# A change to a kernel

A Trainium2 kernel in raw Bass. Each change is traced through the code before it is run; then its result is given, and at the end why.

## The inputs

From the reference program:

~~~python
kernel_name = 'mk_adj_preln_d2_adj_64_d6db37'
_drawn_inputs = setup_inputs
def setup_inputs(seed: int = 0):
    np.random.seed(seed)
    _w = jnp.asarray
    def _rec_inputs():
        import jax
        import jax.numpy as jnp
        _gk = jax.random.key(seed)
        x = -0.0005207 + 1.001 * jax.random.normal(jax.random.fold_in(_gk, 1), (16, 1024, 64), jnp.float32)
        _w = (1.0 + jnp.arange(1024, dtype=jnp.float32)) ** -0.5
        _w = _w / _w.mean()
        _pij = jnp.clip(0.00390625 * _w[:, None] * _w[None, :], 0.0, 1.0)
        _a = jax.random.uniform(jax.random.fold_in(_gk, 2), (16, 1024, 1024)) < _pij
        _a = jnp.logical_or(_a, jnp.eye(1024, dtype=bool))
        _af = _a.astype(jnp.float32)
        _af = _af * jax.random.uniform(jax.random.fold_in(_gk, 3), (16, 1024, 1024), jnp.float32, 0.05, 1)
        adj = _af
        _nm = jnp.ones((16, 1024), dtype=bool)
        nodemask = _nm
        return x, adj, nodemask
    x, adj, nodemask = _rec_inputs()
    def _L0_gnn_setup():
        import jax, jax.numpy as jnp
        import numpy as np
        key = jax.random.key(seed)
        k1, k2 = jax.random.split(key)
        B, N, D = (8, 4096, 64)
        x = jax.random.normal(k1, (B, N, D), dtype=jnp.float32)
        A = jax.random.uniform(k2, (B, N, N), dtype=jnp.float32)
        return {'x': x, 'A': A}
    _L0_gnn_all = _L0_gnn_setup()
    _L0_gnn_in = {k: v for k, v in _L0_gnn_all.items() if k in ()}
    del _L0_gnn_all
    def _L1_gnn_setup():
        import jax, jax.numpy as jnp
        import numpy as np
        B, N, C, H = (8, 512, 64, 128)
        T, K = (10, 2)
        TAUS = (0.25, 0.5, 0.75)
        WTS = (0.25, 0.5, 0.25)
        EPS_GIN = 0.0
        AVG_DEG = 32.0
        key = jax.random.key(seed)
        ks = jax.random.split(key, 6)
        x = jax.random.normal(ks[0], (B, N, C), jnp.float32)
        u = jax.random.uniform(ks[1], (B, N, N))
        a = u < AVG_DEG / N
        adj = jnp.maximum(a, jnp.swapaxes(a, 1, 2)).astype(jnp.float32)
        mask = jax.random.bernoulli(ks[2], 0.9, (B, N))
        W1 = jax.random.normal(ks[3], (C, H), jnp.float32) / np.float32(np.sqrt(C))
        b1 = jnp.zeros((H,), jnp.float32)
        W2 = jax.random.normal(ks[4], (H, C), jnp.float32) / np.float32(np.sqrt(H))
        b2 = jnp.zeros((C,), jnp.float32)
        return {'x': x, 'adj': adj, 'mask': mask, 'W1': W1, 'b1': b1, 'W2': W2, 'b2': b2}
    _L1_gnn_all = _L1_gnn_setup()
    _L1_gnn_in = {k: v for k, v in _L1_gnn_all.items() if k in ('W1', 'b1', 'W2', 'b2', )}
    del _L1_gnn_all
    return {
        "x": x,
        "adj": adj,
        "nodemask": nodemask,
        "L1_gnn_W1": _L1_gnn_in["W1"],
        "L1_gnn_b1": _L1_gnn_in["b1"],
        "L1_gnn_W2": _L1_gnn_in["W2"],
        "L1_gnn_b2": _L1_gnn_in["b2"],
    }
def setup_inputs(seed=0):
    import zlib
    import numpy as np
    out = dict(_drawn_inputs(seed))
    spreads = {'L1_gnn_b1': (0.0, 0.1), 'L1_gnn_b2': (0.0, 0.1)}
    factors = {}
    for name, (base, spread) in spreads.items():
        noise = np.random.default_rng([zlib.crc32(name.encode()), seed]).standard_normal(out[name].shape)
        drawn = base * np.exp(spread * noise) if base else spread * noise
        out[name] = jnp.asarray(drawn.astype(out[name].dtype))
    for name, factor in factors.items():
        out[name] = (out[name] * factor).astype(out[name].dtype)
    return out
~~~

## The kernel

This version passes the check below. Parts that the changes do not touch are left out, as marked.

~~~python
import itertools
from collections import Counter
from contextlib import ExitStack
import concourse.bass as bass
from concourse import mybir
ALU = mybir.AluOpType
ACT = mybir.ActivationFunctionType
F32 = mybir.dt.float32
F16 = mybir.dt.float16
I32 = mybir.dt.int32
AX = mybir.AxisListType.X
B, N, C, H = 16, 1024, 64, 128
P = 128
T = N // P
NP = B // 2
TAUS = (0.25, 0.5, 0.75)
WTS = (0.25, 0.5, 0.25)
HSCALE = 4096.0
BIG = 1.0e9
NOMATCH = 9999.0
COLS = 512
CLAG, HEAD = 1, 10
ROW = N + 2 * C + 2 * C + 8
R_H1, R_X1, R_NV, R_NB, R_DST, R_MK = N, N + 2 * C, N + 4 * C, N + 4 * C + 2, N + 4 * C + 4, N + 4 * C + 6
FEAT = ROW - R_X1
BLOCKS = {"b2a": (1, 512, 256), "b2b": (0, 768, 256), "hub": (1, 0, 128), "b1": (0, 128, 384)}
LANES1 = [384, 384, 384, 384, 360, 208, 112, 48]
LANES2 = [512, 512, 352, 160]
CHUNKS = (
    [[("b2a", 1, 1, 256), ("b2a", 2, 1, 256)], [("b2a", 3, 1, 160), ("b2b", 1, 1, 256), ("b2b", 2, 1, 96)]]
    + [[("hub", d, 1, 128) for d in range(d0, min(d0 + 4, 16))] for d0 in (1, 5, 9, 13)]
    + [[("hub", 16, 16, 32)], [("hub", 32, 32, 8), ("hub", 64, 64, 2)]]
    + [[("b1", d, 1, LANES1[d])] for d in range(1, 5)] + [[("b1", d, 1, LANES1[d]) for d in range(5, 8)]])
OF = {"b2": [0, 1], "hub": list(range(2, 8)), "b1": list(range(8, 13))}
HUB_LANES = 184
HUB_LISTS = [(0, 56, 128), (16, 12, 32), (32, 46, 8), (48, 2, 8), (64, 54, 2), (80, 10, 2), (96, 44, 2), (112, 0, 2)]
HUB_PARTS = [(32, 96, 16), (8, 24, 32), (2, 6, 64), (0, 2, 128)]
IOTAS = {16: 0, 32: 512, 64: 768}
NETS = {
    "b1": [[(0, 1), (2, 3)], [(4, 5), (6, 7)], [(0, 2), (1, 3)], [(4, 6), (5, 7)], [(1, 2), (5, 6)],
# ... lines 41 to 43 left out
LANES = {"b1": LANES1, "b2": LANES2}
RANK0 = {"b1": 128, "b2": 512, "hub": 0}
COEFS = {
# ... lines 47 to 50 left out
CF_ID, CF_BIASQ, CF_WQ, CF_EPS, CF_LOW, CF_KEY, CF_DST, CF_CAP, CF_N = 0, 128, 131, 134, 135, 136, 144, 152, 160
(CH_ID, CH_2K, CH_4K, CH_ONE, CH_512, CH_OFF, CH_SEL) = range(7)
def merge_stages(n):
    p = 1
    while p < n:
        k = p
        while k >= 1:
            yield p, k
            k //= 2
        p *= 2
def stage_views(x, p, k):
    if k == p:
        v = x.rearrange("q (b h p) n -> q b h (p n)", h=2, p=p)
        return v[:, :, 0, :], v[:, :, 1, :], None
    c = 2 * p // k
    v = x.rearrange("q (b c k) n -> q b c (k n)", c=c, k=k)
    return v[:, :, 1:c - 1:2, :], v[:, :, 2:c:2, :], v[:, :, 0:c:c - 1, :]
HUB_STAGES = [(16, p, k) for p, k in merge_stages(16)]
# ... lines 69 to 71 left out
    def __init__(self):
        self.steps, self.nth, self.count = [], {}, Counter()
        self.bank, self.uses = {}, Counter()
        self.m_left = []
    def do(self, kind, *args):
        self.nth[kind, *args] = self.count[kind]
        self.count[kind] += 1
        self.steps.append((kind, *args))
    def use(self, ring, *key):
        self.bank[ring, *key] = self.uses[ring]
        self.uses[ring] += 1
def plan():
    pl = Plan()
    do, use = pl.do, pl.use
    def pause(n):
        for _ in range(n):
            yield
    def first_layer(g, b):
        results, counts = [], []
        for t in range(T):
            do("adj", g, b, t)
            counts.append(t)
            if len(counts) > CLAG:
                do("cnt", g, b, counts.pop(0))
            if results:
                do("res", g, b, results.pop())
            for hf in range(2):
                yield
                do("msg", g, b, t, hf)
            if t % 4 == 3:
                results.append(t - 3)
            yield
        do("res", g, b, results.pop())
        while counts:
            do("cnt", g, b, counts.pop(0))
        yield
    def number(g, b):
        do("thin", g, b)
        for t in range(T):
            do("abs", g, b, t)
            if t == 1:
                do("n1", g, b)
            if t == 5:
                do("hi", g, b)
            if t >= 2:
                do("rem", g, b, t - 2)
                yield
        do("dg", g, b)
        do("rem", g, b, T - 2)
        do("rem", g, b, T - 1)
        for ch in range(2):
            use("T", "key", g, b, ch)
        do("key", g, b)
        yield
        do("lo", g, b)
        yield
        for k in range(T):
            for ch in range(2):
                use("T", "sc", g, b, k, ch)
                do("sc", g, b, k, ch)
            do("cn", g, b, k)
            if k >= 1:
                do("sca", g, b, k - 1)
            yield
        do("sca", g, b, T - 1)
        do("ldf", g, b)
        yield
    def prepare(g):
        do("n0", g)
        yield
        for b in range(2):
            yield from first_layer(g, b)
            yield from number(g, b)
        do("lx", g + 1) if g + 1 < NP else None
        yield
    def fill(g, blk):
        _, r0, width = BLOCKS[blk]
        for rt in range(r0 // P, (r0 + width) // P):
            for b in range(2):
                do("ldr", g, b, rt)
        for rt in range(r0 // P, (r0 + width) // P):
            for b in range(2):
                use("T", "pos", g, b, rt)
                do("pos", g, b, rt)
                use("T", "turn", g, b, rt)
                do("turn", g, b, rt)
                yield
    def coefficients(g):
        for b in range(2):
            do("dgv", g, b)
            for ch in range(2):
                use("T", "nvr", g, b, ch)
                do("nvr", g, b, ch)
            yield
        for ch in range(2):
            use("T", "flg", g, ch)
            do("flg", g, ch)
        for b in range(2):
            for ch in range(2):
                do("co", g, b, ch)
                yield
        do("any", g)
    def gather(g, blk):
        to_mul, to_copy = [], []
        for c in OF[blk]:
            use("G", g, c)
            for half in range(2):
                do("gd", g, c, half)
                if to_copy:
                    copy(to_copy.pop())
                if to_mul:
                    do("gm", *to_mul[0])
                    to_copy.append(to_mul.pop())
                to_mul.append((g, c, half))
                yield
        if to_copy:
            copy(to_copy.pop())
        do("gm", *to_mul[0])
        copy(to_mul[0])
    def copy(a):
        if a[-1]:
            do("gc", *a[:2])
    def compare(g, blk):
        for i in range(len(NETS[blk])):
            do("cmp", g, blk, i)
            if i == len(NETS[blk]) - 4:
                rows(g, blk, 0)
            yield
    def rows(g, blk, i):
        use("S", g, blk, i)
        do("cr", g, blk, i)
    def weigh(g, blk):
        n = len(COEFS[blk])
        if blk == "hub":
            rows(g, blk, 0)
        for i in range(n):
            if i + 1 < n:
                rows(g, blk, i + 1)
            do("wm", g, blk, i)
            yield
        if blk == "hub":
            do("red", g)
        else:
            pl.m_left.append(("wz", pl.count["wz"]))
            yield
        do("wz", g, blk)
        yield
    def sort_hub(g, i0, i1):
        if i0 == 0:
            do("slf", g)
        for i in range(i0, i1):
            do("bat", g, i)
            yield
    def finish(g):
        do("ov", g)
        yield
        for ch in range(2):
            for b in range(2):
                use("T", "f1", g, b, ch)
                do("f1", g, b, ch)
            use("T", "f2", g, ch)
            do("f2", g, ch)
            yield
        for ch in range(2):
            pl.m_left.append(("mk", pl.count["mk"]))
            do("yt", g, ch)
            yield
            do("mk", g, ch)
            yield
        for b in range(2):
            do("out", g, b)
    def mix(*gens):
        total = max(n for n, _ in gens)
        done = [0] * len(gens)
        for i in range(total):
            for j, (n, gen) in enumerate(gens):
                while done[j] * total < (i + 1) * n:
                    next(gen, None)
                    done[j] += 1
            yield
        for _, gen in gens:
            yield from gen
    def chain(*gens):
        for gen in gens:
            yield from gen
    def run(gen):
        for _ in gen:
            pass
    do("start")
    do("lx", 0)
    run(prepare(0))
    run(fill(0, "b2a"))
    run(fill(0, "b2b"))
    tail = iter(())
    for g in range(NP):
        early = chain(
            mix((4, gather(g, "b2")), (10, tail)),
            fill(g, "hub"),
            mix((12, gather(g, "hub")),
                (10, chain(coefficients(g), compare(g, "b2"), fill(g, "b1"), weigh(g, "b2")))),
            mix((10, gather(g, "b1")), (14, sort_hub(g, 0, HEAD))),
        )
        late = chain(sort_hub(g, HEAD, len(HUB_STAGES)), compare(g, "b1"), weigh(g, "b1"), weigh(g, "hub"))
        work = chain(early, late)
        if g + 1 < NP:
            run(mix((100, work), (90, chain(prepare(g + 1), fill(g + 1, "b2a"), fill(g + 1, "b2b")))))
        else:
            run(work)
        tail = finish(g)
    run(tail)
    return pl
class Once:
    def __init__(self, e):
        self.e, self.had = e, {}
    def wait_ge(self, sem, value):
        if self.had.get(id(sem), 0) < value:
            self.e.wait_ge(sem, value)
            self.had[id(sem)] = value
class Tally:
    def __init__(self):
        self.n = 0
    def up(self):
        self.n += 1
        return 1
def program(nc, x_d, adj_d, adjt_d, mask_d, w1_d, b1_d, w2_d, b2_d, cf_d, ch_d, ci_d, cr_d, row_d, h1_d, out_d):
    with ExitStack() as ctx:
        def sb(name, shape, dt=F32):
            return ctx.enter_context(nc.sbuf_tensor(name, shape, dt))
        def sem(name):
            return ctx.enter_context(nc.semaphore(name))
        psT = ctx.enter_context(nc.psum_tensor("psT", [P, 2, 512], F32))
        ps = {k: ctx.enter_context(nc.psum_tensor("ps" + k, [P, 512], F32)) for k in ("L", "S0", "S1", "G0", "G1", "M")}
        X = sb("X", [P, 2, T, C])
        H0A = sb("H0A", [P, 2 * T, C + 1])
        XC = sb("XC", [P, 2 * T, C])
        HL = sb("HL", [P, 2, 3, T, C], F16)
        ADJ = sb("ADJ", [P, 2, N])
        ADJT = sb("ADJT", [P, 2, 4, P])
        NEI = sb("NEI", [P, T, N + 2], F16)
        RM = sb("RM", [P, T, N], F16)
        VR = sb("VR", [P, T, ROW], F16)
        RR = sb("RR", [P, 2, R_X1], F16)
        FR = sb("FR", [P, 4, T, FEAT], F16)
        POS = [sb("POSA", [P, 2, T, 384], F16), sb("POSB", [P, 2, T, 256], F16)]
        OHB = sb("OHB", [P, 2, 2, 4 * COLS], F16)
        HUB = sb("HUB", [P, 2 * 16 * HUB_LANES])
        WA = {"b1": sb("W8", [P, 10, 384]), "b2": sb("W4", [P, 5, 512])}
        Z = sb("Z", [P, 2, N])
        COEF = sb("COEF", [P, 2, N], F16)
        RQ = sb("RQ", [P, 2, 512], F16)
        HID = sb("HID", [P, 2, 512])
        DG = sb("DG", [P, T, P], F16)
        ROWS = sb("ROWS", [P, N], F16)
        ANY = sb("ANY", [1, NP])
        CF = sb("CF", [P, CF_N])
        CH = sb("CH", [P, 7, P], F16)
        CI = sb("CI", [P, 896], F16)
# ... lines 329 to 332 left out
        MK = sb("MK", [P, B * T], F16)
        ST = sb("ST", [P, 6, 2 * T])
        SK = sb("SK", [P, 8, T])
        RS = sb("RS", [P, T])
        IDX = sb("IDX", [P, 2, T], I32)
        FLC = sb("FLC", [P, 2, T], F16)
        FB = sb("FB", [P, 5])
        MARK = sb("MARK", [P, 1])
        idf = CF[:, CF_ID:CF_ID + P]
        idh = CH[:, CH_ID, :]
        MU8 = HID[:, 1, 0:P // 4].bitcast(mybir.dt.uint8)
        RED = HUB[:, 2 * 16 * HUB_LANES - P:2 * 16 * HUB_LANES]
        fl_row, id_row = ROWS[0:1, :], ROWS[32:33, :]
        hb = [HUB[:, 16 * HUB_LANES * i:16 * HUB_LANES * (i + 1)] for i in range(2)]
        def feat(v, at, w=1):
            return v[:, :, at:at + 2 * w].bitcast(F32)
        d_const, d_x, d_sca, d_feat, d_h1 = (sem(n) for n in ("d_const", "d_x", "d_sca", "d_feat", "d_h1"))
        d_adj, d_adjt, d_row, d_out = (
            [sem(f"{n}{i}") for i in range(2)] for n in ("d_adj", "d_adjt", "d_row", "d_out"))
        CONST = 11 * 16
        t_full, p_msg, p_gm, p_cr, p_ws, p_yt, p_mask = (
            sem(n) for n in ("t_full", "p_msg", "p_gm", "p_cr", "p_ws", "p_yt", "p_mask"))
        t_empty, g_empty, a_sd, a_sign, a_nei, a_rank, a_abs, a_hi, a_cn, a_cq, a_slf, a_ov, a_in = (
            sem(n) for n in ("t_empty", "g_empty", "a_sd", "a_sign", "a_nei", "a_rank", "a_abs", "a_hi", "a_cn", "a_cq",
                             "a_slf", "a_ov", "a_in"))
# ... lines 358 to 365 left out
        nth, bank, steps = pl.nth, pl.bank, pl.steps
        def t_use(*key):
            return bank["T", *key]
        def t_bank(u):
            return psT[:, u % 2, :]
        def count_before(kind, step):
            return sum(1 for s in steps[:steps.index(step)] if s[0] == kind)
        GATHERED = {(g, blk): 1 + max(nth["gm", g, c, 1] for c in OF[blk]) for g in range(NP) for blk in OF}
        ROWED = {g: 1 + max(nth[s] for s in steps if s[0] == "cr" and s[1] == g) for g in range(NP)}
        SUMMED = {(s[1], s[2]): 1 + i for i, s in enumerate(s for s in steps if s[0] == "wz" and s[2] != "hub")}
        WZED = {g: 1 + max(nth["wz", g, blk] for blk in OF) for g in range(NP)}
        FLAGS = 2 * 16
        def m_left(u):
            kind, k = pl.m_left[u]
            return {"wz": v_wz, "mk": v_fa}[kind], k + 1
        def positions(g, blk, half):
            _, r0, width = BLOCKS[blk]
            return max(t_use("turn", g, b, rt) for b in range(2) for rt in range(r0 // P, (r0 + width) // P)) + 1
        def turned(g, blk):
            return positions(g, blk, 0)
        def sync(e):
            w = Once(e)
            for kind, *a in steps:
                if kind == "start":
                    for dst, src in (
# ... lines 391 to 395 left out
                            (MU8, mask_d.rearrange("b (t p) -> (b t) p", p=P))):
                        e.dma_start(dst, src).then_inc(d_const, 16)
                elif kind == "lx":
                    g, = a
                    if g:
                        w.wait_ge(o_x1, 4 * g)
                    for i in range(2):
                        e.dma_start(X[:, i], x_d[2 * g + i].rearrange("(t p) c -> p t c", p=P)).then_inc(d_x, 16)
                elif kind == "adj":
                    g, b, t = a
                    n = nth["adj", g, b, t]
                    if n >= 2:
                        w.wait_ge(a_sign, n - 1)
                    e.dma_start(ADJ[:, n % 2, :], adj_d[2 * g + b, t * P:t * P + P, :]).then_inc(d_adj[n % 2], 16)
                    for hf in range(2):
                        if n:
                            w.wait_ge(p_msg, 2 * n + hf - 1)
                        e.dma_start(ADJT[:, hf], adjt_d[2 * g + b, t, :, 4 * hf:4 * hf + 4]).then_inc(d_adjt[hf], 16)
                elif kind == "lo":
                    g, b = a
                    w.wait_ge(v_h1, 2 * g + b + 1)
                    e.dma_start(h1_d[2 * g + b].rearrange("(t p) c -> p t c", p=P), feat(VR, R_H1, C)).then_inc(d_h1, 16)
                elif kind == "ldf":
                    g, b = a
                    w.wait_ge(d_sca, 128 * (2 * g + b + 1))
                    if g >= 2:
                        w.wait_ge(d_out[g % 2], 256 * (g // 2))
                    n0 = (2 * g + b) * N
                    e.dma_start(FR[:, (2 * g + b) % 4].bitcast(I32), row_d[n0:n0 + N, R_X1 // 2:ROW // 2].rearrange("(t p) f -> p t f", p=P)
                                ).then_inc(d_feat, 16)
                elif kind == "ldr":
                    g, b, rt = a
                    n = nth["ldr", g, b, rt]
                    w.wait_ge(d_sca, 128 * (2 * g + b + 1))
                    if n >= 2:
                        w.wait_ge(t_full, t_use("turn", *filled[n - 2]) + 1)
                    n0 = (2 * g + b) * N + rt * P
                    e.dma_start(RR[:, n % 2].bitcast(I32), row_d[n0:n0 + P, 0:R_X1 // 2]).then_inc(d_row[n % 2], 16)
            w.wait_ge(d_out[0], 128 * NP)
            w.wait_ge(d_out[1], 128 * NP)
            w.wait_ge(d_h1, 16 * B)
        filled = [tuple(s[1:]) for s in steps if s[0] == "ldr"]
        def tensor(e):
            w = Once(e)
            m_use = 0
            def t_free(*key):
                u = t_use(*key)
                if u >= 2:
                    w.wait_ge(t_empty, u - 1)
                return t_bank(u)
            def messages(g, b, t, hf):
                w.wait_ge(d_adjt[hf], 16 * (nth["adj", g, b, t] + 1))
                w.wait_ge(v_h0, g + 1)
                if t % 4 == 0 and hf == 0:
# ... lines 450 to 455 left out
            def keys(g, b):
                w.wait_ge(v_dg, 2 * g + b + 1)
                for ch in range(2):
                    o = t_free("key", g, b, ch)
                    for j in range(4):
                        e.matmul(o[:, j * P:j * P + P], CH[:, CH_512, :], DG[:, 4 * ch + j, :], start=(j == 0),
                                 stop=False, skip_group_check=True)
                    e.matmul(o, CH[32:33, CH_ONE, :], id_row[:, 512 * ch:512 * ch + 512], start=False, stop=True,
                             skip_group_check=True).then_inc(t_full, 1)
# ... lines 465 to 478 left out
            def positions_up(g, b, rt):
                n = nth["ldr", g, b, rt]
                w.wait_ge(d_row[n % 2], 16 * (n // 2 + 1))
                o = t_free("pos", g, b, rt).bitcast(F16)
                for k in range(T):
                    m = e.transpose(o[:, k * P:k * P + P], RR[:, n % 2, k * P:k * P + P], idh)
                m.then_inc(t_full, 1)
            def turn(g, b, rt):
                n = nth["ldr", g, b, rt]
                o = t_free("turn", g, b, rt)
                h1 = RR[:, n % 2, R_H1:R_H1 + 2 * C].bitcast(F32)
                e.matmul(o[C * b:C * b + C, 0:P], h1, idf, start=True, stop=True).then_inc(t_full, 1)
            def valid_rows(g, b, ch):
                w.wait_ge(v_dgv, 2 * g + b + 1)
                o = t_free("nvr", g, b, ch)
                for j in range(4):
                    m = e.matmul(o[:, j * P:j * P + P], CH[:, CH_ONE, :], DG[:, 4 * ch + j, :], start=(j == 0),
                                 stop=(j == 3), skip_group_check=True)
                m.then_inc(t_full, 1)
            def flags(g, ch):
                w.wait_ge(o_flag, 2 * (g + 1))
                o = t_free("flg", g, ch)
                for j in range(4):
                    for b in range(2):
                        m = e.matmul(o[0:32, j * P:j * P + P], FLC[:, b, 4 * ch + j:4 * ch + j + 1].to_broadcast([P, 32]),
                                     idh, start=(j == 0 and b == 0), stop=(j == 3 and b == 1), skip_group_check=True)
                m.then_inc(t_full, 1)
            def gather(g, c, half):
                u, n = bank["G", g, c], nth["gd", g, c, half]
                bk, cols = ps[f"G{u % 2}"], sum(nd * nn for _, _, nd, nn in CHUNKS[c])
                w.wait_ge(v_oh, n + 1)
                w.wait_ge(v_lo, 2 * (g + 1))
                if half == 0 and u >= 2:
                    w.wait_ge(g_empty, u - 1)
                for kk in range(4):
                    k = 4 * half + kk
                    for part in range(2):
                        for b in range(2):
                            m = e.matmul(bk[C * b:C * b + C, 0:cols], HL[:, part, (2 * g + b) % 3, k, :],
                                         OHB[:, n % 2, b, kk * cols:kk * cols + cols],
                                         start=(k == 0 and part == 0), stop=(k == T - 1 and part == 1),
                                         skip_group_check=True)
                m.then_inc(p_gm, 1)
# ... lines 522 to 563 left out
            def first_product(g, b, ch):
                w.wait_ge(v_ov, g + 1)
                o = t_free("f1", g, b, ch)
                e.matmul(o, W1[C * b:C * b + C, :], Z[C * b:C * b + C, g % 2, 512 * ch:512 * ch + 512], start=True,
                         stop=True).then_inc(t_full, 1)
            def second_product(g, ch):
                o = t_free("f2", g, ch)
                for b in range(2):
                    w.wait_ge(t_empty, t_use("f1", g, b, ch) + 1)
                    m = e.matmul(o[C * b:C * b + C, :], W2[:, :], HID[:, b, :], start=True, stop=True,
                                 skip_group_check=True)
                m.then_inc(t_full, 1)
            def turn_back(g, ch):
                w.wait_ge(t_empty, t_use("f2", g, ch) + 1)
                if m_use:
                    w.wait_ge(*m_left(m_use - 1))
                for j in range(4):
                    at = 512 * ch + j * P
                    m = e.transpose(ps["M"][:, j * P:j * P + P], Z[:, g % 2, at:at + P], idf)
                m.then_inc(p_yt, 1)
# ... lines 584 to 617 left out
        MOVES, FINAL = {}, {}
        for blk, spares in (("b1", 3), ("b2", 2)):
# ... lines 620 to 633 left out
        def scalar(e):
            w, own = Once(e), Tally()
            def deviation(n):
                w.wait_ge(v_var, n + 1)
                e.activation(ST[:, 3, :], ST[:, 2, :], ACT.Sqrt, bias=CF[:, CF_EPS:CF_EPS + 1],
                             scale=1.0 / C).then_inc(a_sd, 1)
# ... lines 640 to 650 left out
            def distance(g, b, t):
                w.wait_ge(o_thin, 2 * g + b + 1)
                e.activation(RM[:, t, :], VR[:, t, 0:N], ACT.Abs, bias=SK[:, 3, t:t + 1]).then_inc(a_abs, 1)
            def rank(g, b):
# ... lines 655 to 658 left out
                for t in range(T):
                    w.wait_ge(a_rank, (T - 1) * (2 * g + b) + t - 1) if t > 1 else None
                    m = e.activation(DG[:, 4 * (t % 2):4 * (t % 2) + 4, :].rearrange("p t c -> p (t c)").bitcast(
                        mybir.dt.int8), psT[:, :, :].rearrange("p i c -> p (i c)"), ACT.Sign, bias=SK[:, 5, t:t + 1],
                        accum_out=RS[:, t:t + 1])
                    if t < T - 1:
                        m.then_inc(a_rank, 1)
                m.then_inc(t_empty, 2)
            def high_parts(g, b):
                w.wait_ge(v_h1, 2 * g + b + 1)
                if 2 * g + b >= 3:
                    w.wait_ge(p_gm, max(GATHERED[(2 * g + b - 3) // 2, blk] for blk in OF))
                e.activation(HL[:, 0, (2 * g + b) % 3], feat(VR, R_H1, C), ACT.Copy, scale=HSCALE).then_inc(a_hi, 1)
            def coded(g, b, k, ch):
                u = t_use("sc", g, b, k, ch)
                w.wait_ge(t_full, u + 1)
                e.activation(VR[:, k, 512 * ch:512 * ch + 512], t_bank(u), ACT.Relu,
                             bias=CF[:, CF_LOW:CF_LOW + 1]).then_inc(t_empty, 1)
            def valid(g, b, k):
                w.wait_ge(t_empty, t_use("sc", g, b, k, 1) + 1)
                e.activation(NEI[:, k, 2:N + 2], VR[:, k, 0:N], ACT.Sign,
                             accum_out=feat(VR, R_NV)[:, k, :]).then_inc(a_cn, 1)
            def positions_down(g, b, rt):
                u = t_use("pos", g, b, rt)
                blk, = [n for n, (_, r0, width) in BLOCKS.items() if r0 <= rt * P < r0 + width]
                area, r0, _ = BLOCKS[blk]
                before = {"b2a": (g - 1, "hub"), "b2b": (g - 1, "b1"), "hub": (g, "b2"), "b1": (g, "b2")}[blk]
                w.wait_ge(t_full, u + 1)
                if before[0] >= 0:
                    w.wait_ge(p_gm, GATHERED[before])
                e.activation(POS[area][:, b, :, rt * P - r0:rt * P - r0 + P],
                             t_bank(u).bitcast(F16).rearrange("p (k n) -> p k n", n=P), ACT.Copy).then_inc(t_empty, 1)
            def turned_down(g, b, rt):
                u = t_use("turn", g, b, rt)
                w.wait_ge(t_full, u + 1)
                if g >= 2:
                    w.wait_ge(p_yt, 2 * (g - 1))
                e.activation(Z[C * b:C * b + C, g % 2, rt * P:rt * P + P], t_bank(u)[C * b:C * b + C, 0:P],
                             ACT.Copy, scale=HSCALE).then_inc(t_empty, 1)
            def counts(g, b, ch):
                u = t_use("nvr", g, b, ch)
                w.wait_ge(t_full, u + 1)
                if g:
                    w.wait_ge(p_cr, ROWED[g - 1])
                e.activation(COEF[:, b, 512 * ch:512 * ch + 512], t_bank(u), ACT.Copy).then_inc(t_empty, 1)
            def flag_row(g, ch):
                u = t_use("flg", g, ch)
                w.wait_ge(t_full, u + 1)
                if g:
                    w.wait_ge(v_ov, g)
                    w.wait_ge(a_ov, g)
                e.activation(fl_row[:, 512 * ch:512 * ch + 512], t_bank(u)[0:1, :], ACT.Copy).then_inc(t_empty, 1)
            def coefficients(g, b, ch):
                co = COEF[:, b, 512 * ch:512 * ch + 512]
                parts = (RQ[:, 0, :], RQ[:, 1, :], co)
                w.wait_ge(t_empty, t_use("nvr", g, b, ch) + 1)
                if nth["co", g, b, ch]:
                    w.wait_ge(o_coef, nth["co", g, b, ch])
                for q, o in enumerate(parts):
                    if q == 2:
                        w.wait_ge(a_in, own.n)
                    e.activation(o, co, ACT.Abs, scale=TAUS[q], bias=CF[:, CF_BIASQ + q:CF_BIASQ + q + 1]).then_inc(
                        a_in, own.up())
                w.wait_ge(a_in, own.n)
                for q, o in enumerate(parts):
                    last = e.activation(o, o, ACT.Relu, scale=-WTS[q], bias=CF[:, CF_WQ + q:CF_WQ + q + 1])
                last.then_inc(a_cq, 1)
            def out_of_g(g, c):
                u = bank["G", g, c]
                bk = ps[f"G{u % 2}"]
                w.wait_ge(p_gm, nth["gm", g, c, 1] + 1)
                blk, = [n for n, cs in OF.items() if c in cs]
                if g:
                    if blk == "hub":
                        w.wait_ge(v_ov, g)
                    else:
                        w.wait_ge(p_ws, SUMMED[g - 1, blk])
                at = 0
                for piece, d0, nd, nn in CHUNKS[c]:
# ... lines 738 to 749 left out
                    at += nd * nn
                last.then_inc(g_empty, 1)
            def hub_self(g):
                w.wait_ge(t_empty, turned(g, "hub"))
                if g:
                    w.wait_ge(v_ov, g)
                e.activation(hb[0][:, 56:56 + P], Z[:, g % 2, 0:P], ACT.Copy).then_inc(a_slf, 1)
            def hidden(g, b, ch):
                u = t_use("f1", g, b, ch)
                w.wait_ge(t_full, u + 1)
                if ch:
                    w.wait_ge(t_full, t_use("f2", g, 0) + 1)
                elif g:
                    w.wait_ge(o_fin, 2 * g)
                e.activation(HID[:, b, :], t_bank(u), ACT.Relu, bias=B1[:, 0:1]).then_inc(t_empty, 1)
            def biased(g, ch):
                u = t_use("f2", g, ch)
                w.wait_ge(t_full, u + 1)
                e.activation(Z[:, g % 2, 512 * ch:512 * ch + 512], t_bank(u), ACT.Identity,
                             bias=B2[:, 0:1]).then_inc(t_empty, 1)
# ... lines 770 to 836 left out
        def vector(e):
# ... lines 838 to 857 left out
            def first_norm(g, n):
                w.wait_ge(d_x, 32 * (g + 1))
                if g:
                    w.wait_ge(p_msg, 4 * T * g)
                    w.wait_ge(o_x1, 4 * g)
                h0 = H0A[:, :, 0:C]
                norm(n, X[:, :, :, :].rearrange("p b t c -> p (b t) c"), XC[:, :, :], h0, h0, v_h0)
            def second_norm(g, b, n):
                w.wait_ge(o_x1, 4 * g + 2 * (b + 1))
                w.wait_ge(d_h1, 16 * (2 * g + b)) if 2 * g + b else None
                norm(n, feat(VR, R_X1, C), XC[:, T * b:T * b + T, :], XC[:, T * (1 - b):T * (2 - b), :],
                     feat(VR, R_H1, C), v_h1)
            def low_parts(g, b):
                w.wait_ge(a_hi, 2 * g + b + 1)
                s_ = (2 * g + b) % 3
                e.scalar_tensor_tensor(out=HL[:, 1, s_], in0=feat(VR, R_H1, C), scalar=HSCALE, in1=HL[:, 0, s_],
                                       op0=ALU.mult, op1=ALU.subtract).then_inc(v_lo, 1)
# ... lines 875 to 887 left out
            def count(g, b, t):
                gb = 2 * g + b
                w.wait_ge(o_diag, nth["adj", g, b, t] + 1)
                w.wait_ge(v_pad, 1)
                if gb:
                    w.wait_ge(d_sca, 128 * gb)
                e.tensor_tensor_scan(VR[:, t, 0:N], NEI[:, t, 2:N + 2], NEI[:, t, 1:N + 1], 0.0, ALU.add,
                                     ALU.add).then_inc(v_cum, 1)
            def removed(g, b, t):
                rm = RM[:, t, :]
                w.wait_ge(a_abs, nth["abs", g, b, t] + 1)
                e.tensor_scalar(rm, rm, SK[:, 4, t:t + 1], -4096.0, ALU.is_equal, ALU.mult).then_inc(v_rem, 1)
            def diagonals(col, step, done):
                before = [s for s in steps[:steps.index(step)] if s[0] in ("dg", "dgv")]
                if before:
                    kind, g, b = before[-1]
                    if kind == "dg":
                        w.wait_ge(t_empty, t_use("key", g, b, 1) + 1)
                    else:
                        w.wait_ge(t_full, t_use("nvr", g, b, 1) + 1)
                e.tensor_tensor(DG[:, :, :], idh.unsqueeze(1).to_broadcast([P, T, P]),
                                col.unsqueeze(2).to_broadcast([P, T, P]), ALU.mult).then_inc(done, 1)
            def one_hots(g, c, half):
# ... lines 911 to 914 left out
                for b in range(2):
                    oh = OHB[:, n % 2, b, 0:4 * cols].rearrange("p (k c) -> p k c", k=4)
                    at = 0
                    for piece, d0, nd, nn in CHUNKS[c]:
                        w.wait_ge(t_empty, positions(g, piece, half))
                        pos = POS[BLOCKS[piece][0]][:, b, 4 * half:4 * half + 4, 0:nn]
                        if nd == 1:
# ... lines 922 to 928 left out
                                    [P, 4, nd, nn]), ALU.is_equal)
                        at += nd * nn
                last.then_inc(v_oh, 1)
            def compare(g, blk, i):
                wa, r0 = WA[blk], RANK0[blk]
                if i == 0:
                    w.wait_ge(g_empty, bank["G", g, OF[blk][-1]] + 1)
                    w.wait_ge(t_empty, max(turned(g, x) for x in BLOCKS if x.startswith(blk)))
                    if g:
                        w.wait_ge(p_ws, SUMMED[g - 1, blk])
                for hi, lo, top, dst, nn in MOVES[blk, i]:
                    a = Z[:, g % 2, r0:r0 + nn] if hi is None else wa[:, hi, 0:nn]
                    w.wait_ge(v_in, max(done.get((blk, s_), 0) for s_ in (hi, lo, dst)))
                    e.tensor_tensor(wa[:, dst, 0:nn], a, wa[:, lo, 0:nn], ALU.min).then_inc(v_in, own.up())
                    done[blk, dst], done[blk, hi] = own.n, own.n
                for hi, lo, top, dst, nn in MOVES[blk, i]:
                    a = Z[:, g % 2, r0:r0 + nn] if hi is None else wa[:, hi, 0:nn]
                    w.wait_ge(v_in, max(done.get((blk, s_), 0) for s_ in (hi, top)))
                    e.tensor_tensor(wa[:, top, 0:nn], a, wa[:, lo, 0:nn], ALU.max).then_inc(v_in, own.up())
                    done[blk, lo], done[blk, top] = own.n, own.n
            def weigh(g, blk, i):
                bk = ps[f"S{bank['S', g, blk, i] % 2}"]
                w.wait_ge(p_cr, nth["cr", g, blk, i] + 1)
                if blk == "hub":
                    part, d0, nd = COEFS[blk][i]
                    v = hub_part(part)[:, d0:d0 + nd, :]
                    w.wait_ge(v_in, ends[g])
                    e.tensor_tensor(v, v, bk[:, 0:nd * v.shape[2]].rearrange("p (d n) -> p d n", n=v.shape[2]),
                                    ALU.mult).then_inc(v_wm, 1)
                    return
                at = 0
                for d, nn in COEFS[blk][i]:
                    v = WA[blk][:, FINAL[blk][d], 0:nn]
                    w.wait_ge(v_in, done[blk, FINAL[blk][d]])
                    last = e.tensor_tensor(v, v, bk[:, at:at + nn], ALU.mult)
                    at += nn
                last.then_inc(v_wm, 1)
            def lists(buf, at, size, lanes):
                return buf[:, at:at + size * lanes].rearrange("p (d n) -> p d n", n=lanes)
# ... lines 968 to 971 left out
            def hub_part(part):
                return (L16[0][:, :, 88:184], L32[0][:, :, 20:44], L64[1][:, :, 4:10], L128[0])[part]
# ... lines 974 to 1000 left out
            def add_up(g):
                w.wait_ge(v_wm, 1 + max(nth[s] for s in steps if s[0] == "wm" and s[1:3] == (g, "hub")))
                for part, (r0, nn, _) in enumerate(HUB_PARTS):
                    last = e.tensor_reduce(RED[:, r0:r0 + nn], hub_part(part).rearrange("p d n -> p n d"), AX, ALU.add)
                last.then_inc(v_red, 1)
# ... lines 1006 to 1016 left out
            def masked(g, ch):
                mk = FR[:, 2 * (g % 2):2 * (g % 2) + 2, 4 * ch:4 * ch + 4, R_MK - R_X1:R_MK - R_X1 + 2].bitcast(F32)
                w.wait_ge(p_yt, 2 * g + ch + 1)
                w.wait_ge(t_full, t_use("f2", g, 1) + 1)
                e.tensor_tensor(HID[:, ch, :].rearrange("p (t b c) -> p t b c", b=2, c=C),
                                ps["M"][:, :].rearrange("p (t b c) -> p t b c", b=2, c=C),
                                mk.rearrange("p b t o -> p t b o").to_broadcast([P, 4, 2, C]), ALU.mult).then_inc(v_fa, 1)
# ... lines 1024 to 1029 left out
                def link(ins):
                    ins.then_inc(f_l, 1)
                    e.wait_ge(f_l, 1)
                    e.sem_clear(f_l)
# ... lines 1034 to 1085 left out
            for kind, *a in steps:
# ... lines 1087 to 1104 left out
                elif kind == "dg":
                    g, b = a
                    w.wait_ge(o_thin, 2 * g + b + 1)
                    diagonals(SK[:, 0, :], ("dg", g, b), v_dg)
                elif kind == "dgv":
                    g, b = a
                    w.wait_ge(d_feat, 16 * (2 * g + b + 1))
                    diagonals(feat(FR[:, (2 * g + b) % 4], R_NV - R_X1)[:, :, 0], ("dgv", g, b), v_dgv)
                elif kind == "any":
                    g, = a
                    w.wait_ge(t_empty, t_use("flg", g, 1) + 1)
                    e.tensor_reduce(ANY[0:1, g:g + 1], fl_row, AX, ALU.add).then_inc(v_any, 1)
                elif kind == "gd":
# ... lines 1118 to 1132 left out
        def gpsimd(e):
            w, own = Once(e), Tally()
            def no_loops(g, b, t):
                nd0 = NEI[:, t, 2 + t * P:2 + t * P + P]
                w.wait_ge(a_nei, nth["adj", g, b, t] + 1)
                e.tensor_tensor(nd0, nd0, CH[:, CH_OFF, :], ALU.mult).then_inc(o_diag, 1)
            def thin(g, b):
# ... lines 1140 to 1169 left out
                w.wait_ge(o_in, own.n)
                e.tensor_scalar(at, at, NOMATCH, None, ALU.add).then_inc(o_thin, 1)
            def index(g, b):
                gb = 2 * g + b
                w.wait_ge(t_empty, t_use("key", g, b, 1) + 1)
                e.tensor_scalar(IDX[:, gb % 2, :], RS[:, :], 0.5, 0.5 * (N - 1) + N * gb, ALU.mult, ALU.add).then_inc(
                    o_idx, 1)
            def update(g, b, t0):
                gb = 2 * g + b
                w.wait_ge(v_l, nth["res", g, b, t0] + 1)
                if gb:
                    w.wait_ge(d_sca, 128 * gb)
                e.tensor_tensor(feat(VR, R_X1, C)[:, t0:t0 + 4, :], X[:, b, t0:t0 + 4, :],
                                XC[:, T * b + t0:T * b + t0 + 4, :], ALU.add).then_inc(o_x1, 1)
            def scatter(g, b, t):
                gb = 2 * g + b
                w.wait_ge(a_cn, nth["cn", g, b, t] + 1)
                w.wait_ge(v_h1, gb + 1)
                w.wait_ge(o_x1, 2 * (gb + 1))
                w.wait_ge(o_thin, gb + 1)
                w.wait_ge(o_idx, gb + 1)
                e.indirect_dma_start(row_d[:, :], bass.IndirectOffsetOnAxis(ap=IDX[:, gb % 2, t:t + 1], axis=0),
                                     VR[:, t, :].bitcast(I32), None).then_inc(d_sca, 16)
            def over(g, b):
                gb = 2 * g + b
                w.wait_ge(d_feat, 16 * (gb + 1))
                if g:
                    w.wait_ge(o_flag, gb - 1)
                    w.wait_ge(t_full, t_use("flg", g - 1, 1) + 1)
                e.tensor_tensor(SK[:, 6 + b, :], feat(FR[:, gb % 4], R_NB - R_X1)[:, :, 0], CF[:, CF_CAP:CF_CAP + T],
                                ALU.subtract).then_inc(o_in, own.up())
                w.wait_ge(o_in, own.n)
                e.tensor_scalar(FLC[:, b, :], SK[:, 6 + b, :], 0.0, None, ALU.is_gt).then_inc(o_flag, 1)
            def add_coefficients(g, b, ch):
                co = COEF[:, b, 512 * ch:512 * ch + 512]
                w.wait_ge(a_cq, nth["co", g, b, ch] + 1)
                e.tensor_tensor(co, co, RQ[:, 0, :], ALU.add).then_inc(o_in, own.up())
                w.wait_ge(o_in, own.n)
                e.tensor_tensor(co, co, RQ[:, 1, :], ALU.add).then_inc(o_coef, 1)
            def finished(g, ch):
                x1 = FR[:, 2 * (g % 2):2 * (g % 2) + 2, 4 * ch:4 * ch + 4, 0:2 * C].bitcast(F32)
                w.wait_ge(v_fa, 2 * g + ch + 1)
                e.tensor_tensor(x1, x1, HID[:, ch, :].rearrange("p (t b c) -> p b t c", b=2, c=C), ALU.add).then_inc(
                    o_fin, 1)
            def put(g, b):
                fr = FR[:, (2 * g + b) % 4]
                w.wait_ge(o_fin, 2 * (g + 1))
                for rt in range(T):
                    dst = fr[:, rt, R_DST - R_X1:R_DST - R_X1 + 2].bitcast(I32)
                    e.indirect_dma_start(out_d, bass.IndirectOffsetOnAxis(ap=dst, axis=0),
                                         fr[:, rt, 0:2 * C].bitcast(F32), None).then_inc(d_out[g % 2], 16)
# ... lines 1221 to 1242 left out
        def _(e):
            tensor(e)
        @block.scalar
        def _(e):
            scalar(e)
        @block.vector
        def _(e):
            vector(e)
        @block.gpsimd
        def _(e):
            gpsimd(e)
        @block.sync
        def _(e):
            sync(e)
# ... lines 1257 to 1289 left out
def kernel(x, adj, nodemask, L1_gnn_W1, L1_gnn_b1, L1_gnn_W2, L1_gnn_b2):
# ... lines 1291 to 1301 left out
    for name, a in given.items():
        a = np.ascontiguousarray(a)
        arrays[f"in_{name}"] = a
        args.append(nc.dram_tensor(f"in_{name}", a.shape, mybir.dt.from_np(a.dtype),
                                   kind="ExternalInput").ap())
    rows = nc.dram_tensor("rows", (B * N, ROW // 2), I32, kind="Internal").ap()
    h1 = nc.dram_tensor("h1", (B, N, C), F32, kind="Internal").ap()
    out = nc.dram_tensor("out_0", (B * N, C), F32, kind="ExternalOutput").ap()
# ... lines 1310 to 1313 left out
~~~

## The check

Each version is built for the chip and then run in the instruction-level simulator with its race detector on. The run must end, and the outputs must be finite and agree with the reference within bounds. A version can fail by a data race, a semaphore race, a deadlock, NaN or inf, wrong values, a read of memory that it has not written, or a refusal by the build. The simulator fills memory that was never written with NaN and refuses most reads of bytes that still belong to an earlier tile. The race detector takes semaphore waits and drains, with what follows from them, as order. Queue order serves between TensorE's matmuls and transposes, except in the row-tile case below; on another engine it does not order a compute instruction's write after an earlier compute instruction's read, whatever the distance. It also counts as data races, when nothing orders them, two engines on one PSUM bank and 32-partition quadrant, reads included; two matmuls from different row tiles of one tiling mode into one bank and quadrant; and two Pool instructions in which different Q7 cores both read or both write the same 16 partitions, the cores being counted from each operand's start partition. A wait on an engine's compute instruction covers its earlier compute instructions. Most reads of SBUF or PSUM bytes last written under another tensor's name are refused, padding included.

## Change 1, to the kernel above

~~~diff
--- before.py
+++ after.py
@@ -19,19 +19,20 @@
 BIG = 1.0e9
 NOMATCH = 9999.0
 COLS = 512
-CLAG, HEAD = 1, 10
+CLAG, HEAD, MAIN, AHEAD, AHEAD0 = 1, 10, 100, 100, 150
 ROW = N + 2 * C + 2 * C + 8
 R_H1, R_X1, R_NV, R_NB, R_DST, R_MK = N, N + 2 * C, N + 4 * C, N + 4 * C + 2, N + 4 * C + 4, N + 4 * C + 6
 FEAT = ROW - R_X1
-BLOCKS = {"b2a": (1, 512, 256), "b2b": (0, 768, 256), "hub": (1, 0, 128), "b1": (0, 128, 384)}
+BLOCKS = {"b1": (0, 128, 384), "hub": (1, 0, 128), "b2a": (0, 512, 256), "b2b": (1, 768, 256)}
 LANES1 = [384, 384, 384, 384, 360, 208, 112, 48]
 LANES2 = [512, 512, 352, 160]
 CHUNKS = (
-    [[("b2a", 1, 1, 256), ("b2a", 2, 1, 256)], [("b2a", 3, 1, 160), ("b2b", 1, 1, 256), ("b2b", 2, 1, 96)]]
+    [[("b1", d, 1, LANES1[d])] for d in range(1, 5)] + [[("b1", d, 1, LANES1[d]) for d in range(5, 8)]]
     + [[("hub", d, 1, 128) for d in range(d0, min(d0 + 4, 16))] for d0 in (1, 5, 9, 13)]
     + [[("hub", 16, 16, 32)], [("hub", 32, 32, 8), ("hub", 64, 64, 2)]]
-    + [[("b1", d, 1, LANES1[d])] for d in range(1, 5)] + [[("b1", d, 1, LANES1[d]) for d in range(5, 8)]])
-OF = {"b2": [0, 1], "hub": list(range(2, 8)), "b1": list(range(8, 13))}
+    + [[("b2a", 1, 1, 256), ("b2a", 2, 1, 256)], [("b2a", 3, 1, 160)], [("b2b", 1, 1, 256), ("b2b", 2, 1, 96)]])
+OF = {"b1": [0, 1, 2, 3, 4], "hub": [5, 6, 7, 8, 9, 10], "b2a": [11, 12], "b2b": [13]}
+GROUPS = {"b1": "b1", "hub": "hub", "b2a": "b2", "b2b": "b2"}
 HUB_LANES = 184
 HUB_LISTS = [(0, 56, 128), (16, 12, 32), (32, 46, 8), (48, 2, 8), (64, 54, 2), (80, 10, 2), (96, 44, 2), (112, 0, 2)]
 HUB_PARTS = [(32, 96, 16), (8, 24, 32), (2, 6, 64), (0, 2, 128)]
@@ -134,15 +135,15 @@
                 do("sca", g, b, k - 1)
             yield
         do("sca", g, b, T - 1)
-        do("ldf", g, b)
         yield
-    def prepare(g):
-        do("n0", g)
-        yield
-        for b in range(2):
-            yield from first_layer(g, b)
-            yield from number(g, b)
-        do("lx", g + 1) if g + 1 < NP else None
+    def prepare(g, b):
+        if b == 0:
+            do("n0", g)
+            yield
+        yield from first_layer(g, b)
+        yield from number(g, b)
+        if b == 1 and g + 1 < NP:
+            do("lx", g + 1)
         yield
     def fill(g, blk):
         _, r0, width = BLOCKS[blk]
@@ -157,6 +158,8 @@
                 do("turn", g, b, rt)
                 yield
     def coefficients(g):
+        for b in range(2):
+            do("ldf", g, b)
         for b in range(2):
             do("dgv", g, b)
             for ch in range(2):
@@ -257,24 +260,43 @@
     def run(gen):
         for _ in gen:
             pass
+    def prepared():
+        for g in range(NP):
+            for b in range(2):
+                for _ in prepare(g, b):
+                    yield (g, b)
+        while True:
+            yield (NP + 9, 0)
+    stream = prepared()
+    left = [None]
+    def until(g, b):
+        while True:
+            if left[0] is None:
+                left[0] = next(stream)
+            if left[0] > (g, b):
+                return
+            left[0] = None
+            yield
     do("start")
     do("lx", 0)
-    run(prepare(0))
-    run(fill(0, "b2a"))
-    run(fill(0, "b2b"))
+    run(until(0, 1))
+    run(fill(0, "b1"))
+    run(fill(0, "hub"))
     tail = iter(())
     for g in range(NP):
-        early = chain(
-            mix((4, gather(g, "b2")), (10, tail)),
-            fill(g, "hub"),
-            mix((12, gather(g, "hub")),
-                (10, chain(coefficients(g), compare(g, "b2"), fill(g, "b1"), weigh(g, "b2")))),
-            mix((10, gather(g, "b1")), (14, sort_hub(g, 0, HEAD))),
-        )
-        late = chain(sort_hub(g, HEAD, len(HUB_STAGES)), compare(g, "b1"), weigh(g, "b1"), weigh(g, "hub"))
-        work = chain(early, late)
+        work = chain(
+            mix((10, gather(g, "b1")), (10, tail)),
+            mix((12, gather(g, "hub")), (14, chain(coefficients(g), compare(g, "b1")))),
+            fill(g, "b2a"),
+            mix((4, gather(g, "b2a")), (6, chain(pause(1), sort_hub(g, 0, 6)))),
+            fill(g, "b2b"),
+            mix((2, gather(g, "b2b")), (4, sort_hub(g, 6, HEAD))),
+            weigh(g, "b1"),
+            sort_hub(g, HEAD, len(HUB_STAGES)),
+            compare(g, "b2"), weigh(g, "b2"), weigh(g, "hub"))
         if g + 1 < NP:
-            run(mix((100, work), (90, chain(prepare(g + 1), fill(g + 1, "b2a"), fill(g + 1, "b2b")))))
+            ahead = chain(until(g + 1, 1), fill(g + 1, "b1"), fill(g + 1, "hub"), until(g + 2, 0))
+            run(mix((MAIN, work), ((AHEAD0 if g == 0 else AHEAD), ahead)))
         else:
             run(work)
         tail = finish(g)
@@ -373,7 +395,7 @@
         GATHERED = {(g, blk): 1 + max(nth["gm", g, c, 1] for c in OF[blk]) for g in range(NP) for blk in OF}
         ROWED = {g: 1 + max(nth[s] for s in steps if s[0] == "cr" and s[1] == g) for g in range(NP)}
         SUMMED = {(s[1], s[2]): 1 + i for i, s in enumerate(s for s in steps if s[0] == "wz" and s[2] != "hub")}
-        WZED = {g: 1 + max(nth["wz", g, blk] for blk in OF) for g in range(NP)}
+        WZED = {g: 1 + max(nth["wz", g, blk] for blk in RANK0) for g in range(NP)}
         FLAGS = 2 * 16
         def m_left(u):
             kind, k = pl.m_left[u]
@@ -682,7 +704,7 @@
                 u = t_use("pos", g, b, rt)
                 blk, = [n for n, (_, r0, width) in BLOCKS.items() if r0 <= rt * P < r0 + width]
                 area, r0, _ = BLOCKS[blk]
-                before = {"b2a": (g - 1, "hub"), "b2b": (g - 1, "b1"), "hub": (g, "b2"), "b1": (g, "b2")}[blk]
+                before = {"b1": (g - 1, "b2a"), "hub": (g - 1, "b2b"), "b2a": (g, "b1"), "b2b": (g, "hub")}[blk]
                 w.wait_ge(t_full, u + 1)
                 if before[0] >= 0:
                     w.wait_ge(p_gm, GATHERED[before])
@@ -727,7 +749,7 @@
                 u = bank["G", g, c]
                 bk = ps[f"G{u % 2}"]
                 w.wait_ge(p_gm, nth["gm", g, c, 1] + 1)
-                blk, = [n for n, cs in OF.items() if c in cs]
+                blk, = [GROUPS[n] for n, cs in OF.items() if c in cs]
                 if g:
                     if blk == "hub":
                         w.wait_ge(v_ov, g)
@@ -932,8 +954,8 @@
             def compare(g, blk, i):
                 wa, r0 = WA[blk], RANK0[blk]
                 if i == 0:
-                    w.wait_ge(g_empty, bank["G", g, OF[blk][-1]] + 1)
-                    w.wait_ge(t_empty, max(turned(g, x) for x in BLOCKS if x.startswith(blk)))
+                    w.wait_ge(g_empty, bank["G", g, OF["b1" if blk == "b1" else "b2b"][-1]] + 1)
+                    w.wait_ge(t_empty, max(turned(g, x) for x in BLOCKS if GROUPS[x] == blk))
                     if g:
                         w.wait_ge(p_ws, SUMMED[g - 1, blk])
                 for hi, lo, top, dst, nn in MOVES[blk, i]:
~~~

### Trace

**1. Hunks in order.**
- Constants: `MAIN, AHEAD, AHEAD0 = 100, 100, 150`. `BLOCKS` swaps areas (b1 and b2a in POS[0], hub and b2b in POS[1]). `CHUNKS`/`OF` are renumbered to 14 chunks: b1 0–4, hub 5–10, b2a 11–12, b2b 13. `GROUPS` is added.
- `number` loses `do("ldf", g, b)`; `prepare` now takes `(g, b)`; `coefficients` issues both `ldf` (FR, d_feat).
- `prepared`/`until` make one stream of preparations. The work list is reordered, and the ahead list runs to `until(g + 2, 0)`.
- `WZED` iterates over `RANK0`.
- `positions_down` gets a new `before` table (p_gm, POS).
- `out_of_g` maps chunk to group (p_ws, v_ov).
- `compare` waits on g_empty of b2b's last chunk and on t_empty over `GROUPS`.

**2. Chunk tables.** b1's five chunks hold 384, 384, 384, 384 and 360+208+112=680 columns in the tuple as printed. LANES1 indices 5–7 give 208+112+48=368, and index 4 is 360, so the fifth chunk is 368. b2a has 512 and 160, b2b 256+96=352. All are at most 512 fp32, one bank. The ranks 512–767 and 768–1023 are unchanged, so the lanes 512, 512, 352 and 160 are still filled.

**3. POS areas.** POS[0] is 384 wide and takes b1 (384) and b2a (256). POS[1] is 256 wide and takes hub (128) and b2b (256). The last readers are gathers, reached through `one_hots`. `before` makes b2a wait for b1 of the same g, b2b for hub of the same g, next b1 for b2a, next hub for b2b. Each names the previous tenant of its area, so the overwrite is ordered by `w.wait_ge(p_gm, GATHERED[before])`.

**4. FR.** Does a later `ldf` break its ring? It waits `d_sca >= 128*(2g+b+1)` and, for g>=2, `d_out[g % 2] >= 256*(g//2)`, which covers 2 b × 8 rt × 16 for each earlier g of the same parity. `dgv` and `over` wait on d_feat. The `out` step of g-2 sits in the tail mixed into work(g-1), earlier in the plan. This closes.

**5. Groups and sums.** `SUMMED` is keyed by `wz` steps, which still carry b1 and b2. `GROUPS[n]` turns b2a/b2b into b2 before the lookup. `compare` for b2 waits on g_empty of chunk 13, the last b2 chunk, which covers 11 and 12. WZED over `RANK0` gives the keys b1, b2 and hub. No KeyError and no missing wait appears.

**6. Yield counts of preparation.** `first_layer` yields 3 per t plus 1, so 25. `number` yields 6 (t=2..7), 1, 1, 8 and 1, so 17. `prepare(g,0)` has 1+25+17+1=44 and `prepare(g,1)` has 43. `fill` of b1 yields 6 and of hub 2. `until` keeps the one item it pulled too many, so call n of a fresh `until` corresponds to item n.

**7. Yield counts of work.** b1 gather and tail: calls 1–10. The hub mix: `coefficients` yields 6 and `compare` yields L = len(NETS["b1"]), partly left out, so max(14, 6+L); write it 14+s with s>=0. With s=0 these are calls 11–24. `fill` b2a: 25–28. The b2a gather mix: 29–35. `fill` b2b: 36–39. The b2b gather mix: 40–43, with its last `gm` in call 44. A larger L only moves the later ones further back.

**8. First round, g=0.** Ahead is 87 + 8 + 44 = 139 calls against the weight 150. `hi(1,1)` is in item 29 of prepare(1,1) (25 for the first layer, t=2,3,4, then t=5), so call 44+29=73. At i=72, work has made ceil(7300/150)=49 calls. The last b2b `gm` is in call 44+s, so it precedes for s<=5. `fill(1,"b1")` starts at ahead call 88, work call 59, past its `before`. `hi(2,0)` comes later still, at ahead call 125, work call 84. The first round is consistent for a modest L.

**9. Middle round, g=1.** Iteration 0 ended with `until(g + 2, 0)`, so prepare(2,0) is already consumed. Ahead for g=1 therefore begins directly with prepare(2,1). Its `hi` is in item 29, hence ahead call 29. Both weights are 100, so one call each per trip, with work first. When `hi(2,1)` enters `steps`, work(1) has made 29 calls: it is at the start of the b2a mix, or before it when s>0. `fill(1,"b2b")` starts at call 36+s.

**10. What does `hi(2,1)` wait for?** `high_parts(2,1)` has 2g+b=5>=3, so it executes `w.wait_ge(p_gm, max(GATHERED[(2g + b - 3) // 2, blk] for blk in OF))`. (5-3)//2=1, and `OF` includes b2b. With 28 `gm` per g, the value is 56: the second half of chunk 13 of g=1. The wait is genuine: HL slot 5%3=2 last held gb=2, i.e. (1,0), which the gathers of g=1 read.

**11. Can p_gm reach 56?** The tensor engine's `gather(1,13,·)` waits `v_oh`. `one_hots` on the vector engine waits `t_empty >= positions(1,"b2b",half)`, the use number of b2b's last turn plus one. That increment comes from `turned_down`/`positions_down` on the scalar engine, in steps `pos`/`turn` from work call 36 on. Those steps follow `hi(2,1)` in the plan. The printed vector and sync loops take `steps` in order; the scalar loop is left out, but its per-step functions and counts use the same plan. The Trainium skill (architecture page) gives each engine its own instruction stream, and the ScalarE queue is strict FIFO. So the scalar engine stops at `hi`, never copies b2b's positions, and the gather never completes.

**12. Does some other order release it?** A different L cannot: a larger L delays b2b and L<=8 leaves s=0, still 36 against 29. The old plan prepared both b of g+1 inside one round, putting `hi(g+1,1)` at about ahead call 73 of 90, after all gathers. The new one-sample lead moved it to call 29. Each later round with g+1 < NP repeats the same pattern.

**13. Remaining places.** `fill(g+1,"b1")` for g>=1 starts at ahead call 44 after b2b's `ldr`/`pos` steps end at 39+s, so the RR ring does not interleave for s up to 4 or 5. Hub at call 50 follows b2b's last `gm` at 44+s. The last round runs only work. These close, but lie behind the stop.

**14. Weighing.** Ring, area and sum renames hold. The scalar wait in round g=1 depends on its own later instructions through vector and tensor, on every schedule. The forecast is that the run stops in that round, scalar at `hi(2,1)`, tensor and vector waiting on it.

Verdict before the run: it deadlocks (chance of passing: 5 in 100).

### Result

The version failed with a semaphore race.

~~~text
SemaphoreRace: DVE (I-15253) waits for semaphore $103 d_feat >= 16, which can be met by SP (I-30682) (incremented it to 16) and also by SP (I-30683) (incremented it to 32): on hardware the wait may pass after either.
~~~

## Trying a fix

DVE's `dgv` of (0, 0) waits `d_feat >= 16`. The change puts both `ldf` steps at the head of `coefficients`. SP then passes `d_sca` 128 and 256 with all sixteen scatters finished, and issues I-30682 and I-30683 with no order between their completions; the message reports increments to 16 and 32. `over` has the same wait. While both loads share `d_feat` and `dgv` waits for 16, the second load must start only after the first's increment. A wait for `16 * gb` in `ldf` supplies this for every sample, whoever consumes the data.

Steps 9 to 11 find a second fault: in round 1 `hi` of (2, 1) stands at ahead call 29, while the last b2b `gm` stands in work call 44+s. The pace must put it later. `AHEAD` at 55 reaches call 29 in trip 51, after 51 work calls.

~~~diff
--- before.py
+++ after.py
@@ -20,5 +20,5 @@
 NOMATCH = 9999.0
 COLS = 512
-CLAG, HEAD, MAIN, AHEAD, AHEAD0 = 1, 10, 100, 100, 150
+CLAG, HEAD, MAIN, AHEAD, AHEAD0 = 1, 10, 100, 55, 150
 ROW = N + 2 * C + 2 * C + 8
 R_H1, R_X1, R_NV, R_NB, R_DST, R_MK = N, N + 2 * C, N + 4 * C, N + 4 * C + 2, N + 4 * C + 4, N + 4 * C + 6
@@ -441,4 +441,6 @@
                     g, b = a
                     w.wait_ge(d_sca, 128 * (2 * g + b + 1))
+                    if 2 * g + b:
+                        w.wait_ge(d_feat, 16 * (2 * g + b))
                     if g >= 2:
                         w.wait_ge(d_out[g % 2], 256 * (g // 2))
~~~

Each feature load now follows the increments of all earlier ones, so no load can meet an earlier count in another's place. SP waits only for loads it has already issued, so no cycle arises. The pace leaves room for s up to 7 in later rounds; the first round allows 5. Preparation of g+2 may run past the work list, still before the tail. The risk lies in left-out step handlers and a further fault hidden behind the first. Chance of passing: 70 in 100.

The patched version passed the check.

The passing run confirms the two hunks together; the `AHEAD` hunk was not tested alone, so no run shows the stall. It was not run on a chip. The `d_feat` wait cures the race and gives up the overlap of the two feature loads, with SP held at the second until the first has landed. `AHEAD` at 55 gives up part of the interleaving from round 1 on. Its margin is a count of calls that rests partly on left-out `NETS` lines.

## Why change 1 failed

A wait for a count is safe from an uncounted increment that is ordered after the wait, or after the increments that it counted; the second `ldf` was ordered after neither. The passing kernel issued each load at the end of its own `number`, and the second needed sample 1's scatters, which Pool issues. What ordered them behind the first load's increment is not traced here.

The result on a chip could be wrong too (not run): the Trainium skill's DMA page says two DMAs in flight on one semaphore can fill the count together before the first has landed, so `dgv` could read an incomplete `FR` slot.

The trace in hindsight. Step 4 went wrong. It tested the reuse of FR's slots and passed the loads with "`dgv` and `over` wait on d_feat", assuming that a count of 16 meant the first load. Step 1 had noted that `coefficients` issues both loads; the shared `.then_inc(d_feat, 16)` with no wait on `d_feat` between them showed the fault, and it is met in round g=0, which step 8 had called consistent.

The stall of steps 9 to 12 recounts correctly: `hi(2,1)` enters the plan at ahead call 29, before `fill(1, "b2b")`. It lies in round g=1, behind the reported race, and no run shows it, so the deadlock of step 14's verdict is not the failure that the run reported.

A smaller slip: step 2 lists four b1 chunks of 384, where `LANES1[4]` makes the fourth 360, and gives 680 before 368.

To carry over. When a change moves DMA loads that share one semaphore and some wait asks for an earlier one's count alone, check that the later one is ordered after the earlier one's full count or after that wait, or that each has its own semaphore.
